# One graph convolution and two graph attention layers over 50000 edges

A Trainium2 kernel in raw Bass, and a series of changes to it. Each change is traced through the code, then its result is given.

The kernel keeps 3125 node rows in SBUF as 25 tiles of 128 and treats the edges as 104 groups of four 128-edge blocks. For the convolution, TensorE expands node rows to edges with one-hot matmuls, ScalarE scales them by the edge weights, Pool scatters them into `sup_d` by indirect DMA, and a later stage reloads and sums them into `SUP`. Each attention layer projects the rows, gathers source rows from `tab_d` into the four slots of `GATH`, scores the edges on VectorE and ScalarE, spills the rows, and then weighs and sums them per destination. The work is divided into stages, each with its own semaphores and PSUM tensors, and within a stage the engines are ordered by counted waits on those semaphores. Buffers such as `U`, `GATH`, `OHT` and `LBC` rotate over two or four slots, so each wait count is tied to a group number or a turn.

## The inputs

The reference program's inputs, by name, type and shape:

~~~text
x: float32 [3125, 256]
src: int32 [50000]
dst: int32 [50000]
edge_weight: float32 [50000]
L0_gnn_W: float32 [512, 256]
L0_gnn_b: float32 [256]
L1_gnn_Wl0: float32 [256, 256]
L1_gnn_Wr0: float32 [256, 256]
L1_gnn_att0: float32 [8, 32]
L1_gnn_b0: float32 [256]
L1_gnn_Wl1: float32 [256, 256]
L1_gnn_Wr1: float32 [256, 256]
L1_gnn_att1: float32 [8, 32]
L1_gnn_b1: float32 [256]
~~~

## The kernel

This version passes the check below. Parts that the changes do not touch are left out, as marked.

~~~python
import concourse.bass as bass
from concourse import mybir
from contextlib import ExitStack
FP32 = mybir.dt.float32
BF16 = mybir.dt.bfloat16
I32 = mybir.dt.int32
ALU = mybir.AluOpType
ACT = mybir.ActivationFunctionType
AX = mybir.AxisListType.X
P = 128
N, D, H, E = 3125, 256, 8, 50000
C = D // H
NT = -(-N // P)
NP = NT * P
TAIL = N - (NT - 1) * P
NB = -(-E // P)
EB = NB + 1
EP = EB * P
CHUNKS = P // H
NI = -(-(NB + NT - 1) // CHUNKS) * CHUNKS
RUN = NI // CHUNKS
G = 4
NG = NI // G
IR = NI // G
NJ = NT - 1
VS = EB // G + NJ
VD = NG + NJ
XW = D + H
RW = D + 2 * H
UW = D + 1
BIG = 1.0e30
NO_EDGE_DST = float(NP + 800)
NOWHERE = -5000.0
SKIP = 60000.0
PIECES = 5
SLOPE = 0.2
EPS = 1e-5
LAST_EDGES = E - (P - 1) * EB
# ... lines 39 to 47 left out
def build(nc, x, src, dst, edge_weight, W0, b0, gat, out):
    top = ExitStack()
    def sb(name, shape, dt):
        return top.enter_context(nc.sbuf_tensor(name, shape, dt))
    def dram(name, shape, dt):
        return nc.dram_tensor(name, shape, dt)
# ... lines 54 to 61 left out
    def stage():
# ... lines 63 to 70 left out
        def sem(name):
            sems.append(nc.alloc_semaphore(name=f"s{k}_{name}"))
            return sems[-1]
        ps = lambda name, shape: ctx.enter_context(nc.psum_tensor(f"p{k}_{name}", shape, FP32))
        return ctx, sem, ps
    with top:
# ... lines 77 to 95 left out
        X = sb("X", [P, NT * D], FP32)
        Xv = X[:, :].rearrange("p (t d) -> p t d", d=D)
        gath = sb("gath", [P, 4 * G * RW], FP32)
        GATH = gath[:, :].rearrange("p (s g w) -> p s g w", s=4, g=G)
        node = sb("node", [P, 3 * NT * RW // 2], FP32)
        TARGET = node[:, 0:NT * RW].rearrange("p (t w) -> p t w", t=NT)
        ACC = node[:, 0:NT * RW].rearrange("p (t w) -> p t w", t=NT)
        SUP = node[:, 0:NT * D].rearrange("p (t d) -> p t d", t=NT)
        DSTM = sb("DSTM", [P, NI], FP32)
        WGT = sb("WGT", [P, NI], FP32)
        RESET = sb("RESET", [P, NI], FP32)
        MASK = sb("MASK", [P, NI], FP32)
        START = sb("START", [P, NI], FP32)
        SRCI = sb("SRCI", [P, NI], I32)
        POSI = sb("POSI", [P, NI], I32)
        JROW = sb("JROW", [1, NI + 2 * P], I32)
        FIRST = sb("FIRST", [P, 2, P], FP32)
        arena = sb("arena", [P, 5 * NI * H + 8], FP32)
        SC = arena[:, 0:NI * H]
        SELF = arena[:, NI * H:2 * NI * H]
        EX = arena[:, 2 * NI * H:4 * NI * H]
        RST = arena[:, 4 * NI * H:5 * NI * H + 1]
        D1 = EX[:, 0:NI * H]
        FW = EX[:, NI * H:2 * NI * H]
        LBC = sb("LBC", [P, 2, G * P], BF16)
        OHT = sb("OHT", [P, 2, G * P], FP32)
        OH = sb("OH", [P, 2, G, P], FP32)
        work = sb("work", [P, 4 * G * XW], FP32)
        Z = work[:, 0:2 * G * XW].rearrange("p (s w) -> p s w", s=2)
        T = work[:, 2 * G * XW:].rearrange("p (s w) -> p s w", s=2)
        ctx, sem, ps = stage()
        with ctx:
            M = node[:, 0:NT * EB]
            CUM = arena[:, 0:NT * EB]
            tmp_w = work
            SIi = tmp_w[:, 0:EB].bitcast(I32)
            DIi = tmp_w[:, EB:2 * EB].bitcast(I32)
            WL = tmp_w[:, 2 * EB:3 * EB]
            SF = tmp_w[:, 3 * EB:4 * EB]
            DF = tmp_w[:, 4 * EB:5 * EB]
            PV = tmp_w[:, 5 * EB:6 * EB]
            BK = tmp_w[:, 6 * EB:7 * EB]
            POS = tmp_w[:, 7 * EB:8 * EB]
            JUNK = tmp_w[:, 8 * EB:9 * EB]
            small = ctx.enter_context(nc.sbuf_tensor("prep_small", [P, 400], FP32))
            PC = small[:, 0:1].bitcast(I32)
            RT = small[:, 8:8 + NT]
            CD = small[:, 40:40 + NT + NJ]
            OFF = small[:, 96:96 + NT]
            BI = small[:, 128:128 + 2 * NJ].bitcast(I32)
            BI2 = small[:, 176:176 + 2 * NJ].bitcast(I32)
            BND = small[:, 224:224 + 2 * NJ]
            VB = small[:, 344:344 + 2 * NJ]
            VBI = small[:, 176:176 + 2 * NJ].bitcast(I32)
            VBJ = small[:, 128:128 + 2 * NJ].bitcast(I32)
            JC = small[:, 280:280 + G + 2]
            JI = small[:, 296:296 + G + 2].bitcast(I32)
            BIX = small[:, 312:312 + G].bitcast(I32)
            BF = small[:, 320:320 + G]
# ... lines 155 to 157 left out
            LB16 = ctx.enter_context(nc.sbuf_tensor("loc16", [P, G, P], BF16))
            TI = FIRST[:, :, :].rearrange("p k v -> p (k v)").bitcast(I32)
# ... lines 160 to 169 left out
            with nc.Block() as block:
                @block.sync
                def _(sp):
# ... lines 173 to 177 left out
                    sp.dma_start(PC[1:P, :], dst[0:(P - 1) * EB].rearrange("(p c) -> p c", c=EB)[:, EB - 1:EB],
                                 allow_slow_non_contiguous=True).then_inc(loaded, 16)
                    sp.dma_start(Xv[:, 0:NT - 1, :], x[0:(NT - 1) * P, :].rearrange("(t p) d -> p t d", p=P)).then_inc(x_loaded, 16)
                    sp.dma_start(Xv[0:TAIL, NT - 1, :], x[(NT - 1) * P:N, :]).then_inc(x_loaded, 16)
                    sp.wait_ge(edges_ready, 1)
                    for arr, flat in ((SF, src_d), (DF, dst_d), (PV, prev_d), (WL, w_d)):
                        sp.dma_start(flat[:, :].rearrange("b q -> (b q)").rearrange("(p c) -> p c", c=EB), arr).then_inc(edges_stored, 16)
                    sp.dma_start(sup_d[E:E + P, :], arena[:, 0:UW]).then_inc(edges_stored, 16)
                    sp.dma_start(sup_d[E + P:EP, :], arena[0:EP - E - P, 0:UW]).then_inc(edges_stored, 16)
                    sp.wait_ge(edges_ready, 2)
                    sp.dma_start(pos_d[:, :].rearrange("b q -> (b q)").rearrange("(p c) -> p c", c=EB), POS).then_inc(edges_stored, 16)
                    sp.wait_ge(steps_ready, 3)
                    sp.dma_start(step_d[0, 0:NI].rearrange("(g p) -> p g", p=IR), JI[0:IR, 0:G],
                                 allow_slow_non_contiguous=True).then_inc(steps_stored, 16)
                    sp.dma_start(step_d[0, NI:].rearrange("(k p) -> p k", p=P), JI[:, G:G + 2],
                                 allow_slow_non_contiguous=True).then_inc(steps_stored, 16)
                    sp.wait_ge(steps_stored, 32)
                    sp.dma_start(JROW[0:1, :], step_d[:, :]).then_inc(steps_back, 16)
# ... lines 196 to 201 left out
                def _(pool):
                    IMP = dict(allow_small_or_imprecise_dtypes=True)
# ... lines 204 to 306 left out
                def _(pe):
                    pe.wait_ge(counts_ready, 1)
                    pe.matmul(psum_off[:, 0:NT], before[:, :], RT, start=True, stop=False)
                    pe.matmul(psum_off[:, 0:NT], ones[:, :], CD[:, 0:NT], start=False, stop=True)
                    pe.matmul(psum_bnd[:, 0:2 * NJ], ones[:, :], CD[:, 1:1 + 2 * NJ], start=True, stop=True).then_inc(sums_ready, 1)
                    pe.wait_ge(rows_ready, 1)
                    for k, row in enumerate((PV2, PS, PP, PW, RS, MK, NS)):
                        if k >= 4:
                            pe.wait_ge(evac, k - 3)
                        for g in range(G):
                            ins = pe.transpose(psum_tr[k % 4][:, g * IR:(g + 1) * IR], row[:, g, :], ident[0:IR, 0:IR])
                        ins.then_inc(trans, 1)
            with nc.Block() as block:
                scan_tr, scan_ev, ch2 = sem("scan_tr"), sem("scan_ev"), sem("ch2")
                res = sem("res")
                RX = arena[:, 0:NI * H].rearrange("p (r k h) -> p r k h", r=RUN, k=CHUNKS)
                @block.tensor
                def _(pe):
                    pe.wait_ge(res, 1)
                    for r in range(RUN):
                        b = r // 4
                        if b >= 4 and r % 4 == 0:
                            pe.wait_ge(scan_ev, b - 3)
                        ins = pe.transpose(psum_tr[b % 4][:, (r % 4) * P:(r % 4 + 1) * P],
                                           arena[:, r * P:(r + 1) * P], ident[:, :])
                        if r % 4 == 3 or r == RUN - 1:
                            ins.then_inc(scan_tr, 1)
                    pe.wait_ge(x_loaded, 32)
                @block.vector
                def _(dve):
                    link = Chain(dve, ch2)
                    dve.memset(RST[:, NI * H:], 0.0)
                    link(dve.tensor_copy(T[:, 0, 0:2 * P], TI))
                    link(dve.tensor_scalar(FIRST[:, :, :].rearrange("p k v -> p (k v)"), T[:, 0, 0:2 * P], float(P), None, ALU.mult))
                    dve.tensor_copy(RX, RESET[:, :].rearrange("p (k r) -> p r k", k=CHUNKS).unsqueeze(3).broadcast_to([P, RUN, CHUNKS, H])).then_inc(res, 1)
                    for b in range(-(-RUN // 4)):
                        n = min(4, RUN - 4 * b) * P
                        dve.wait_ge(scan_tr, b + 1)
                        dve.tensor_copy(RST[:, b * 4 * P:b * 4 * P + n], psum_tr[b % 4][:, 0:n]).then_inc(scan_ev, 1)
        ctx, sem, ps = stage()
        with ctx:
            U = gath[:, 0:4 * G * UW].rearrange("p (s g w) -> p s g w", s=4, g=G)
            expd = [ps(f"expd{k}", [P, 2, 512]) for k in range(2)]
            loc_in = [sem(f"loc_in{k}") for k in range(2)]
            hot_ready, exp_ready, u_ready, src_ready = sem("hot_ready"), sem("exp_ready"), sem("u_ready"), sem("src_ready")
            scattered = [sem(f"scattered{k}") for k in range(4)]
            turns = NG // 4
            with nc.Block() as block:
                def quads(eng, body):
                    body(0)
                    with eng.Fori(1, turns) as it:
                        body(it)
                @block.sync
                def _(sp):
                    def body(it):
                        for s in range(4):
                            q = 4 * it + s
                            if it is not 0 or s > 1:
                                sp.wait_ge(hot_ready, q - 1)
                            sp.dma_start(LBC[:, s % 2, :], loc_d[bass.ds(G * q, G), :].rearrange("g q -> (g q)").rearrange("(a n) -> a n", a=1)
                                         .broadcast_to([P, G * P])).then_inc(loc_in[s % 2], 16)
                    quads(sp, body)
                @block.vector
                def _(dve):
                    def body(it):
                        for s in range(4):
                            q = 4 * it + s
                            dve.wait_ge(loc_in[s % 2], 16 * (2 * it + s // 2 + 1))
                            if it is not 0 or s > 1:
                                dve.wait_ge(exp_ready, q - 1)
                            dve.tensor_scalar(OHT[:, s % 2, :], LBC[:, s % 2, :], iota_p[:, 0:1], None, ALU.is_equal).then_inc(hot_ready, 1)
                            if it is not 0:
                                dve.wait_ge(scattered[s], 64 * it)
                            dve.tensor_copy(U[:, s, :, D], SRCI[:, bass.ds(G * q, G)]).then_inc(src_ready, 1)
                    quads(dve, body)
                @block.tensor
                def _(pe):
                    def body(it):
                        for s in range(4):
                            q = 4 * it + s
                            pe.wait_ge(hot_ready, q + 1)
                            if it is not 0 or s > 1:
                                pe.wait_ge(u_ready, q - 1)
                            for g, j in enumerate(tiles_at(pe, G * q, G, NT - 1)):
                                ins = pe.matmul(expd[s % 2][:, g // 2, (g % 2) * D:(g % 2 + 1) * D], OHT[:, s % 2, g * P:(g + 1) * P],
                                                Xv[:, bass.ds(j, 1), :], start=True, stop=True)
                            ins.then_inc(exp_ready, 1)
                    quads(pe, body)
                @block.scalar
                def _(act):
                    def body(it):
                        for s in range(4):
                            q = 4 * it + s
                            act.wait_ge(exp_ready, q + 1)
                            if it is not 0:
                                act.wait_ge(scattered[s], 64 * it)
                            act.wait_ge(src_ready, q + 1)
                            for g in range(G):
                                ins = act.activation(U[:, s, g, 0:D], expd[s % 2][:, g // 2, (g % 2) * D:(g % 2 + 1) * D], ACT.Copy,
                                                     scale=WGT[:, bass.ds(G * q + g, 1)])
                            ins.then_inc(u_ready, 1)
                    quads(act, body)
                @block.gpsimd
                def _(pool):
                    for q in range(NG):
                        s = q % 4
                        pool.wait_ge(u_ready, q + 1)
                        pool.nop(nofuse=True)
                        for g in range(G):
                            pool.indirect_dma_start(sup_d[:, :], bass.IndirectOffsetOnAxis(POSI[:, G * q + g:G * q + g + 1], 0), U[:, s, g, :], None,
                                                    bounds_check=EP - 1, oob_is_err=False).then_inc(scattered[s], 16)
                    for s in range(4):
                        pool.wait_ge(scattered[s], 64 * turns)
        ctx, sem, ps = stage()
        with ctx:
            U = gath[:, 0:4 * G * UW].rearrange("p (s g w) -> p s g w", s=4, g=G)
            LS = ctx.enter_context(nc.sbuf_tensor("src_local", [P, 2, G], FP32))
            sums = [ps(f"sums{k}", [P, 512]) for k in range(4)]
            rows_in = [sem(f"rows_in{k}") for k in range(4)]
            cleared, loc_ready, hot_ready, sum_ready, added = (sem("cleared"), sem("loc_ready"), sem("hot_ready"),
# ... lines 427 to 429 left out
            with nc.Block() as block:
# ... lines 431 to 439 left out
                def _(sp):
                    def one(v, s, turn, past):
                        j = sp.value_load(JROW[0:1, bass.ds(NI + v, 1)], min_val=0, max_val=NJ)
                        m = group_of(v - j, EB // G - 1)
                        if past == 4:
                            sp.wait_ge(sum_ready, v - 3)
                        sp.dma_start(U[:, s], sup_rows[bass.ds(m, 1)].rearrange("a p g w -> (a p) g w")).then_inc(rows_in[s], 16)
                    visits(sp, one)
                @block.gpsimd
                def _(pool):
                    pool.memset(SUP, 0.0).then_inc(cleared, 1)
                @block.vector
                def _(dve):
                    def hots(v, s, turn, past):
                        dve.wait_ge(rows_in[s], 16 * (turn + 1))
                        if past >= 2:
                            dve.wait_ge(sum_ready, v - 1)
                        dve.tensor_tensor(LS[:, s % 2, :], U[:, s, :, D], FIRST[:, 0, bass.ds(v, 1)].broadcast_to([P, G]), ALU.subtract).then_inc(loc_ready, 1)
                        dve.wait_ge(loc_ready, v + 1)
                        dve.tensor_tensor(OH[:, s % 2], iota_row[:, :].unsqueeze(1).broadcast_to([P, G, P]),
                                          LS[:, s % 2, :].unsqueeze(2).broadcast_to([P, G, P]), ALU.is_equal).then_inc(hot_ready, 1)
                    def add(v, s, past):
                        j = dve.value_load(JROW[0:1, bass.ds(NI + v, 1)], min_val=0, max_val=NJ)
                        dve.wait_ge(sum_ready, v + 1)
                        if past:
                            dve.wait_ge(added, v)
                        dve.tensor_tensor(SUP[:, bass.ds(j, 1), :], SUP[:, bass.ds(j, 1), :], sums[s][:, 0:D].unsqueeze(1), ALU.add).then_inc(added, 1)
                    def one(v, s, turn, past):
                        hots(v, s, turn, past)
# ... lines 469 to 476 left out
                def _(pe):
                    def one(v, s, turn, past):
                        pe.wait_ge(hot_ready, v + 1)
                        if past == 4:
                            pe.wait_ge(added, v - 3)
                        for g in range(G):
                            ins = pe.matmul(sums[s][:, 0:D], OH[:, s % 2, g, :], U[:, s, g, 0:D], start=(g == 0), stop=(g == G - 1))
                        ins.then_inc(sum_ready, 1)
                    visits(pe, one)
        WB = sb("WB", [P, 4 * D], FP32)
        VEC = sb("VEC", [P, 3, D], FP32)
        STATS = sb("STATS", [P, NT, 8], FP32)
        MOM = sb("MOM", [P, NT, 2], FP32)
        RSTD = sb("RSTD", [P, NT, 2], FP32)
# ... lines 491 to 504 left out
        XS = gath[:, 0:8 * D].rearrange("p (s w) -> p s w", s=4)
        XT = gath[:, 8 * D:12 * D].rearrange("p (s w) -> p s w", s=2)
        def layernorm(dve, moments, rooted, chain, count, normed, summed=None):
            link = Chain(dve, chain, count)
            for t in range(NT):
# ... lines 510 to 524 left out
        with ctx:
# ... lines 526 to 530 left out
            O = work[:, 0:2 * D].rearrange("p (s d) -> p s d", s=2)
            with nc.Block() as block:
                @block.sync
                def _(sp):
                    sp.dma_start(WB[:, :].rearrange("p (k n) -> p k n", k=4), W0.rearrange("(k p) n -> p k n", p=P)).then_inc(w_in, 16)
                    sp.dma_start(VEC[:, 0, :], b0.rearrange("(a n) -> a n", a=1).broadcast_to([P, D])).then_inc(w_in, 16)
                    for k in range(PIECES):
                        sp.wait_ge(normed, k + 1)
                        sp.dma_start(x1_d[:, :].rearrange("(t p) d -> p t d", p=P)[:, piece(k)], Xv[:, piece(k)]).then_inc(stored, 16)
                    sp.wait_ge(stored, 16 * PIECES)
                @block.gpsimd
                def _(pool):
                    pool.memset(gath[:, 12 * D:], 0.0)
                    def one(t, s, turn):
                        if past(t, 4):
                            pool.wait_ge(transposed, t - 3)
                        pool.tensor_copy(XS[:, s, 0:D].unsqueeze(1), Xv[:, bass.ds(t, 1), :])
                        pool.tensor_copy(XS[:, s, D:2 * D].unsqueeze(1), SUP[:, bass.ds(t, 1), :]).then_inc(copied, 1)
                    lagged(pool, one, 0)
                @block.scalar
                def _(act):
                    def one(t, s, turn):
                        act.wait_ge(transposed, t + 1)
                        if past(t, 2):
                            act.wait_ge(product, t - 1)
                        act.activation(XT[:, s % 2, :], psum_t[s % 2][:, :], ACT.Copy).then_inc(evacuated, 1)
                    lagged(act, one, 0)
                    act.wait_ge(moments, 1)
                    act.activation(RSTD[:, :, 0], MOM[:, :, 1], ACT.Sqrt).then_inc(rooted, 1)
# ... lines 560 to 582 left out
                def _(dve):
                    dve.wait_ge(w_in, 32)
                    def one(q, s, turn):
                        s = s % 2
                        link = Chain(dve, chain, 2 * q)
                        dve.wait_ge(product, q + 1)
                        link(dve.tensor_tensor(O[:, s, :], psum_o[s][:, 0:D], VEC[:, 0, :], ALU.add))
                        dve.wait_ge(transposed, q + 1)
                        link(dve.scalar_tensor_tensor(Xv[:, bass.ds(q, 1), :], O[:, s, :].unsqueeze(1), 0.0, Xv[:, bass.ds(q, 1), :], ALU.max, ALU.add))
                    lagged(dve, one, 0)
                    layernorm(dve, moments, rooted, chain, 2 * NT, normed)
        for layer, (Wl, Wr, att, bias) in enumerate(gat):
            ctx, sem, ps = stage()
            with ctx:
# ... lines 597 to 605 left out
                LR = part(0, 8 * RW).rearrange("p (s k w) -> p s k w", s=4, k=2)
                LIN = part(12 * RW, 2 * D).rearrange("p (k w) -> p k w", k=2)
                ZR = part(12 * RW + 2 * D, 2 * D).rearrange("p (s w) -> p s w", s=2)
                S8 = part(12 * RW + 4 * D, 2 * H).rearrange("p (k w) -> p k w", k=2)
                with nc.Block() as block:
# ... lines 611 to 624 left out
                    def _(pool):
                        def copy(t, s):
                            if past(t, 4):
                                pool.wait_ge(transposed, t - 3)
                            pool.tensor_copy(XS[:, s, 0:D].unsqueeze(1), Xv[:, bass.ds(t, 1), :]).then_inc(copied, 1)
                        def one(t, s, turn):
                            if exists(t, 3):
                                copy(t + 3, (s + 3) % 4)
                        for t in range(3):
                            copy(t, t)
                        lagged(pool, one, 0)
                    @block.scalar
                    def _(act):
                        def evacuate(t, s):
                            act.wait_ge(transposed, t + 1)
                            if past(t, 2):
                                act.wait_ge(product, t - 1)
                            act.activation(XT[:, s % 2, 0:D], psum_t[s % 2][:, 0:D], ACT.Copy).then_inc(evacuated, 1)
                        def one(t, s, turn):
                            if exists(t, 1):
                                evacuate(t + 1, (s + 1) % 4)
                            if exists(t):
                                act.wait_ge(product, t + 1)
                                if past(t, 4):
                                    act.wait_ge(rows_stored[s], 16 * turn)
                                act.activation(LR[:, s, :, 0:D], psum_o[s % 2][:, :].rearrange("p (k d) -> p k d", k=2), ACT.Copy).then_inc(rows_copied, 1)
                            if exists(t, -2):
                                act.wait_ge(self_ready, t - 1)
# ... lines 653 to 678 left out
                    def _(dve):
                        dve.wait_ge(w_in, 64)
                        dve.tensor_scalar(VEC[:, 1, :], VEC[:, 2, :], SLOPE, None, ALU.mult).then_inc(att_ready, 1)
                        dve.wait_ge(att_ready, 1)
                        dve.tensor_scalar(VEC[:, 2, :], VEC[:, 2, :], 1.0 - SLOPE, None, ALU.mult).then_inc(att_ready, 1)
                        dve.wait_ge(att_ready, 2)
                        def one(t, s, turn):
                            now, prev = exists(t), past(t, 1)
                            o = (s - 1) % 4
                            if now:
                                dve.wait_ge(rows_copied, t + 1)
                                if prev:
                                    dve.wait_ge(relu_ready, t)
                                dve.tensor_tensor(LIN, LR[:, s, :, 0:D], VEC[:, 1, :].unsqueeze(1).broadcast_to([P, 2, D]),
                                                  ALU.mult).then_inc(lin_ready, 1)
                                if past(t, 2):
                                    dve.wait_ge(sums_ready, t - 1)
                                dve.tensor_tensor(ZR[:, s % 2, :], LR[:, s, 0, 0:D], LR[:, s, 1, 0:D], ALU.add).then_inc(z_ready, 1)
                            if prev:
                                if past(t, 2):
                                    dve.wait_ge(self_ready, t - 1)
                                else:
                                    dve.wait_ge(relu_ready, t)
                                dve.tensor_reduce(S8[:, 0, :], ZR[:, o % 2, :].rearrange("p (h c) -> p h c", c=C), AX, ALU.add)
                                dve.tensor_tensor(S8[:, 1, :], LR[:, o, 0, D:D + H], LR[:, o, 1, D:D + H], ALU.add).then_inc(sums_ready, 1)
                            if now:
                                dve.wait_ge(lin_ready, t + 1)
                                dve.tensor_reduce(LR[:, s, :, D:D + H], LIN.rearrange("p k (h c) -> p k h c", c=C), AX, ALU.add).then_inc(linear, 1)
                                dve.wait_ge(z_ready, t + 1)
                                dve.scalar_tensor_tensor(ZR[:, s % 2, :], ZR[:, s % 2, :], 0.0, VEC[:, 2, :], ALU.max, ALU.mult).then_inc(relu_ready, 1)
                            if prev:
                                dve.wait_ge(sums_ready, t)
                                dve.tensor_tensor(LR[:, o, 1, D + H:RW], S8[:, 0, :], S8[:, 1, :], ALU.add).then_inc(self_ready, 1)
                        lagged(dve, one, 1)
            ctx, sem, ps = stage()
            with ctx:
                expd = [ps(f"expd{k}", [P, G, 512]) for k in range(2)]
                loc_in = [sem(f"loc_in{k}") for k in range(2)]
                gathered = [sem(f"gathered{k}") for k in range(4)]
                spilled = [sem(f"spilled{k}") for k in range(4)]
                hot_ready, exp_ready, z_ready, self_ready, relu_ready, weighted, scored = (
                    sem("hot_ready"), sem("exp_ready"), sem("z_ready"), sem("self_ready"),
                    sem("relu_ready"), sem("weighted"), sem("scored"))
                turns = NG // 4
                with nc.Block() as block:
                    def quads(eng, body):
                        body(0)
                        with eng.Fori(1, turns) as it:
                            body(it)
                    @block.gpsimd
                    def _(pool):
                        for q in range(NG):
                            s = q % 4
                            if q >= 4:
                                pool.wait_ge(z_ready, q - 3)
                                pool.wait_ge(spilled[s], 16 * (q // 4))
                            pool.nop(nofuse=True)
                            for g in range(G):
                                pool.indirect_dma_start(GATH[:, s, g, 0:XW], None, tab_d[:, :],
                                                        bass.IndirectOffsetOnAxis(SRCI[:, G * q + g:G * q + g + 1], 0)).then_inc(gathered[s], 16)
                    @block.sync
                    def _(sp):
                        def spill(q, s, turn):
                            sp.wait_ge(gathered[s], 64 * (turn + 1))
                            sp.dma_start(spill_d[bass.ds(q, 1), :, :].rearrange("a p w -> (a p) w"), GATH[:, s].rearrange("p g w -> p (g w)")).then_inc(spilled[s], 16)
                        def body(it):
                            for s in range(4):
                                q = 4 * it + s
                                if not (it is 0 and s < 2):
                                    sp.wait_ge(hot_ready, q - 1)
                                sp.dma_start(LBC[:, s % 2, :], loc_d[bass.ds(G * q, G), :].rearrange("g q -> (g q)")
                                             .rearrange("(a n) -> a n", a=1).broadcast_to([P, G * P])).then_inc(loc_in[s % 2], 16)
                                if not (it is 0 and s < 2):
                                    ps_, turn = back(it, s, 2, 4)
                                    spill(q - 2, ps_, turn)
# ... lines 754 to 756 left out
                        for s in range(4):
                            sp.wait_ge(spilled[s], 16 * turns)
                    @block.tensor
                    def _(pe):
                        def body(it):
                            for s in range(4):
                                q = 4 * it + s
                                pe.wait_ge(hot_ready, q + 1)
                                if not (it is 0 and s < 2):
                                    pe.wait_ge(z_ready, q - 1)
                                    pe.wait_ge(self_ready, q - 1)
                                for g, j in enumerate(tiles_at(pe, G * q, G, NT - 1)):
                                    ins = pe.matmul(expd[s % 2][:, g, 0:RW], OHT[:, s % 2, g * P:(g + 1) * P],
                                                    TARGET[:, bass.ds(j, 1), :], start=True, stop=True)
                                ins.then_inc(exp_ready, 1)
                        quads(pe, body)
                    @block.vector
                    def _(dve):
                        Zv = Z.rearrange("p s (g w) -> p s g w", g=G)
                        Tv = T.rearrange("p s (g h c) -> p s g h c", g=G, h=H)
                        def hots(q, s2, turn2, first):
                            dve.wait_ge(loc_in[s2], 16 * (turn2 + 1))
                            if not first:
                                dve.wait_ge(exp_ready, q - 1)
                            dve.tensor_scalar(OHT[:, s2, :], LBC[:, s2, :], iota_p[:, 0:1], None, ALU.is_equal).then_inc(hot_ready, 1)
                        def add(q, s4, turn4, first):
                            dve.wait_ge(gathered[s4], 64 * (turn4 + 1))
                            dve.wait_ge(exp_ready, q + 1)
                            if not first:
                                dve.wait_ge(relu_ready, 2 * (q - 1))
                            dve.tensor_tensor(Zv[:, s4 % 2], expd[s4 % 2][:, :, 0:XW], GATH[:, s4, :, 0:XW], ALU.add).then_inc(z_ready, 1)
                        def score(q, s2):
                            dve.wait_ge(relu_ready, 2 * q + 2)
                            TR = Tv[:, s2, :, :, 0:C]
                            dve.tensor_tensor(TR, TR, VEC[:, 2, :].rearrange("p (h c) -> p h c", h=H).unsqueeze(1).broadcast_to([P, G, H, C]),
                                              ALU.mult).then_inc(weighted, 1)
                            dve.wait_ge(weighted, q + 1)
                            dve.tensor_reduce(SC[:, bass.ds(G * H * q, G * H)], T[:, s2, :].rearrange("p (g c) -> p g c", c=C + 1),
                                              AX, ALU.add).then_inc(scored, 1)
                        def body(it):
                            for s in range(4):
                                q = 4 * it + s
                                at0 = it is 0
                                hots(q, s % 2, 2 * it + s // 2, at0 and s < 2)
                                if not (at0 and s < 1):
                                    b, turn = back(it, s, 1, 4)
                                    add(q - 1, b, turn, at0 and s < 3)
                                if not (at0 and s < 2):
                                    score(q - 2, s % 2)
                        quads(dve, body)
                        add(NG - 1, 3, turns - 1, False)
                        score(NG - 2, 0)
                        score(NG - 1, 1)
                    @block.scalar
                    def _(act):
                        Zv = Z.rearrange("p s (g w) -> p s g w", g=G)
                        Tv = T.rearrange("p s (g h c) -> p s g h c", g=G, h=H)
                        def body(it):
                            for s in range(4):
                                q = 4 * it + s
                                act.wait_ge(z_ready, q + 1)
                                if not (it is 0 and s < 2):
                                    act.wait_ge(scored, q - 1)
                                act.activation(SELF[:, bass.ds(G * H * q, G * H)].rearrange("p (g h) -> p g h", g=G),
                                               expd[s % 2][:, :, XW:RW], ACT.Copy).then_inc(self_ready, 1)
                                act.activation(Tv[:, s % 2, :, :, 0:C], Zv[:, s % 2, :, 0:D].rearrange("p g (h c) -> p g h c", h=H),
                                               ACT.Relu).then_inc(relu_ready, 1)
                                act.activation(Tv[:, s % 2, :, :, C], Zv[:, s % 2, :, D:XW], ACT.Copy).then_inc(relu_ready, 1)
                        quads(act, body)
            ctx, sem, ps = stage()
            with ctx:
                psum_f = [ps(f"f{k}", [P, 512]) for k in range(4)]
                BANKS = -(-RUN // 4)
                HALF = BANKS // 2 * 4
                W = NI * H
                SM = ctx.enter_context(nc.sbuf_tensor(f"summary{layer}", [P, 8], FP32))
                CR = ctx.enter_context(nc.sbuf_tensor(f"carries{layer}", [P, 2], FP32))
                KH = ctx.enter_context(nc.sbuf_tensor(f"by_head{layer}", [H, 10, CHUNKS], FP32))
# ... lines 835 to 845 left out
                with nc.Block() as block:
# ... lines 847 to 881 left out
                    def _(pool):
                        pool.memset(ACC, 0.0)
                        pool.wait_ge(masked, 2)
                        for arr, add in ((SC, MASK), (SELF, START)):
                            arr3 = arr.rearrange("p (i h) -> p i h", h=H)
                            pool.tensor_tensor(arr3, arr3, add[:, :].unsqueeze(2).broadcast_to([P, NI, H]), ALU.add).then_inc(barred, 1)
# ... lines 888 to 908 left out
                    def _(act):
                        for dst_buf, full, done in ((D1, to_rows, rows_ev), (FW, to_cols, cols_ev)):
                            for b in range(BANKS):
                                n = min(4, RUN - 4 * b) * P
                                act.wait_ge(full, b + 1)
                                act.activation(dst_buf[:, b * 4 * P:b * 4 * P + n], psum_f[b % 4][:, 0:n], ACT.Copy).then_inc(done, 1)
                        EXv = EX.rearrange("p (i w) -> p i w", w=2 * H)
                        act.wait_ge(shifted, 2)
                        for k, arr in enumerate((SC, SELF)):
                            act.activation(EXv[:, :, k * H:(k + 1) * H], arr.rearrange("p (i h) -> p i h", h=H), ACT.Exp)
                    @block.sync
                    def _(sp):
                        SLOW = dict(allow_slow_non_contiguous=True)
# ... lines 922 to 934 left out
            with ctx:
                sums = [ps(f"sums{k}", [P, 512]) for k in range(4)]
                rows_in = [sem(f"rows_in{k}") for k in range(4)]
                LS = ctx.enter_context(nc.sbuf_tensor(f"dst_local{layer}", [P, 2, G], FP32))
                LD = ctx.enter_context(nc.sbuf_tensor(f"dst_visit{layer}", [P, 4, G], FP32))
# ... lines 940 to 943 left out
                PG = 2
                EXv = EX.rearrange("p (i w) -> p i w", w=2 * H)
                with nc.Block() as block:
                    def quads(eng, body):
                        body(0)
                        with eng.Fori(1, turns) as it:
                            body(it)
# ... lines 951 to 953 left out
                    def weigh(eng, s, g0, g1):
                        V = GATH[:, s, g0:g1, 0:D].rearrange("p g (h c) -> p g h c", h=H)
                        return eng.tensor_tensor(V, V, GATH[:, s, g0:g1, D:D + H].unsqueeze(3).broadcast_to([P, g1 - g0, H, C]), ALU.mult)
                    @block.sync
                    def _(sp):
                        def body(it):
                            for s in range(4):
                                v = 4 * it + s
                                j, q = visit(sp, v)
                                if it is not 0:
                                    sp.wait_ge(sum_ready, v - 3)
                                sp.dma_start(GATH[:, s].rearrange("p g w -> p (g w)"), spill_d[bass.ds(q, 1), :, :].rearrange("a p w -> (a p) w")).then_inc(rows_in[s], 16)
                        quads(sp, body)
                    @block.gpsimd
                    def _(pool):
                        def body(it):
                            for s in range(4):
                                pool.wait_ge(appended, 4 * it + s + 1)
                                weigh(pool, s, 0, PG).then_inc(weighted, 1)
                        quads(pool, body)
                    @block.scalar
                    def _(act):
                        def body(it):
                            for s in range(4):
                                v = 4 * it + s
                                j, q = visit(act, v)
                                if it is not 0:
                                    act.wait_ge(loc_ready, v - 3)
                                act.activation(LD[:, s, :], DSTM[:, bass.ds(G * q, G)], ACT.Copy).then_inc(dst_ready, 1)
                                act.wait_ge(rows_in[s], 16 * (it + 1))
                                act.activation(GATH[:, s, :, D:RW], EXv[:, bass.ds(G * q, G), :], ACT.Copy).then_inc(appended, 1)
                        quads(act, body)
# ... lines 986 to 1018 left out
                        def body(it):
                            for s in range(4):
                                v = 4 * it + s
                                hots(v, s, it, it is 0 and s < 2)
                                if not (it is 0 and s < 2):
                                    add(v - 2, (s - 2) % 4, it is 0 and s < 3)
# ... lines 1025 to 1028 left out
            with ctx:
                XL = EX[:, 0:NT * D].rearrange("p (t d) -> p t d", d=D)
                x1_in = sem("x1_in")
                SW = work[:, 0:NT * H].rearrange("p (t h) -> p t h", h=H)
                DN = work[:, NT * H:2 * NT * H].rearrange("p (t h) -> p t h", h=H)
# ... lines 1034 to 1039 left out
                with nc.Block() as block:
                    @block.sync
                    def _(sp):
                        for k in range(PIECES):
                            sp.dma_start(XL[:, piece(k)], tab_d[:, 0:D].rearrange("(t p) d -> p t d", p=P)[:, piece(k)]).then_inc(rows_in[k], 16)
                        if layer == len(gat) - 1:
                            sp.dma_start(X1, x1_d[:, :].rearrange("(t p) d -> p t d", p=P)).then_inc(x1_in, 16)
                            sp.wait_ge(x1_in, 16)
                    @block.gpsimd
                    def _(pool):
                        pool.wait_ge(chain, 2)
                        for k in range(PIECES):
                            pool.wait_ge(rows_in[k], 16)
                            pool.tensor_tensor(split(XL[:, piece(k)]), split(XL[:, piece(k)]), by_head(SW[:, piece(k)]), ALU.mult).then_inc(own_ready, 1)
                        for k in range(PIECES):
                            pool.wait_ge(gelu_ready, k + 1)
                            pool.tensor_tensor(Xv[:, piece(k)], Xv[:, piece(k)], XL[:, piece(k)], ALU.add)
                    @block.vector
                    def _(dve):
# ... lines 1059 to 1064 left out
                        for k in range(PIECES):
                            Y = XL[:, piece(k)]
# ... lines 1067 to 1071 left out
                    def _(act):
                        for k in range(PIECES):
                            act.wait_ge(gelu_in, k + 1)
                            act.activation(XL[:, piece(k)], XL[:, piece(k)], ACT.Gelu).then_inc(gelu_ready, 1)
# ... lines 1076 to 1080 left out
                def _(sp):
                    for k in range(PIECES):
                        sp.wait_ge(normed, k + 1)
                        t0, t1 = k * (NT // PIECES), min((k + 1) * (NT // PIECES), NT - 1)
                        sp.dma_start(out[t0 * P:t1 * P, :].rearrange("(t p) d -> p t d", p=P), Xv[:, t0:t1, :]).then_inc(stored, 16)
                    sp.dma_start(out[(NT - 1) * P:N, :], Xv[0:TAIL, NT - 1, :]).then_inc(stored, 16)
                    sp.wait_ge(stored, 16 * (PIECES + 1))
                @block.vector
                def _(dve):
                    layernorm(dve, moments, rooted, chain, 0, normed, summed)
                @block.gpsimd
                def _(pool):
                    for k in range(PIECES):
                        pool.tensor_tensor(Xv[:, piece(k)], Xv[:, piece(k)], X1[:, piece(k)], ALU.add).then_inc(summed, 1)
                @block.scalar
                def _(act):
                    act.wait_ge(moments, 1)
                    act.activation(RSTD[:, :, 0], MOM[:, :, 1], ACT.Sqrt).then_inc(rooted, 1)
_INS = ['x', 'src', 'dst', 'edge_weight', 'L0_gnn_W', 'L0_gnn_b', 'L1_gnn_Wl0', 'L1_gnn_Wr0', 'L1_gnn_att0', 'L1_gnn_b0',
        'L1_gnn_Wl1', 'L1_gnn_Wr1', 'L1_gnn_att1', 'L1_gnn_b1']
def kernel(**inputs):
# ... lines 1102 to 1106 left out
    for name in _INS:
        a = np.ascontiguousarray(inputs[name])
        arrays[f"in_{name}"] = a
        ins.append(nc.dram_tensor(f"in_{name}", a.shape, mybir.dt.from_np(a.dtype), kind="ExternalInput").ap())
    out = nc.dram_tensor("out_0", (N, D), FP32, kind="ExternalOutput").ap()
# ... lines 1112 to 1116 left out
~~~

## The check

Each version is built for the chip and then run in the instruction-level simulator with its race detector on. The run must end, and the outputs must be finite and agree with the reference within bounds. A version can fail by a data race (a PSUM bank conflict among them), a semaphore race, a deadlock, NaN or inf, wrong values, a read of memory that it has not written, or a refusal by the build. The simulator fills memory that was never written with NaN and refuses most reads of bytes that still belong to an earlier tile.

## Change 1, to the kernel above

~~~diff
--- before.py
+++ after.py
@@ -331,7 +331,6 @@
                                            arena[:, r * P:(r + 1) * P], ident[:, :])
                         if r % 4 == 3 or r == RUN - 1:
                             ins.then_inc(scan_tr, 1)
-                    pe.wait_ge(x_loaded, 32)
                 @block.vector
                 def _(dve):
                     link = Chain(dve, ch2)
~~~

The change removes the tensor engine's `pe.wait_ge(x_loaded, 32)` at the end of the block that transposes `RX` into `psum_tr`. Two things are to be checked: whether both DMA loads into `Xv` are ordered before the next stage's matmuls into `expd` that read it, and whether every increment of `x_loaded` has landed before the stage that owns the semaphore closes.

SP issues two loads into `Xv`, each with `.then_inc(x_loaded, 16)`: tiles 0 to 23 on 128 partitions, and tile 24 on `TAIL` = 53. In the next stage PE waits on `hot_ready` and, from group 2, on `u_ready`. DVE increments `hot_ready` after `loc_in`, which counts loads of `loc_d`. Neither count contains a load of `x`.

The two increments take `x_loaded` to 16 and then to 32. SP's later printed waits, such as `sp.wait_ge(steps_stored, 32)`, count other transfers or steps of other engines. The Trainium skill's page on DMA says that completion is not FIFO per issuing engine, and those waits do not count `x_loaded`.

The deleted line held PE inside the stage until 32. Without it the stage can close and reset its semaphores while the tail load's increment is still to land. That is a semaphore race on `x_loaded`. The close precedes the first matmul into `expd`, so this fault is met before that matmul reads `Xv`.

Verdict: it fails with a semaphore race.

Result: the version failed with a semaphore race.

~~~text
SemaphoreRace: Pool (I-471) clears semaphore 102:s1_x_loaded from 32 to 0 but is not ordered after these increments of it, which may then land after it:
  SP (I-61) (incremented it to 32)
~~~

## Change 2, to the kernel above

~~~diff
--- before.py
+++ after.py
@@ -123,6 +123,7 @@
         work = sb("work", [P, 4 * G * XW], FP32)
         Z = work[:, 0:2 * G * XW].rearrange("p (s w) -> p s w", s=2)
         T = work[:, 2 * G * XW:].rearrange("p (s w) -> p s w", s=2)
+        GIDX = sb("GIDX", [P, 4, G], I32)
         ctx, sem, ps = stage()
         with ctx:
             M = node[:, 0:NT * EB]
@@ -348,7 +349,7 @@
             U = gath[:, 0:4 * G * UW].rearrange("p (s g w) -> p s g w", s=4, g=G)
             expd = [ps(f"expd{k}", [P, 2, 512]) for k in range(2)]
             loc_in = [sem(f"loc_in{k}") for k in range(2)]
-            hot_ready, exp_ready, u_ready, src_ready = sem("hot_ready"), sem("exp_ready"), sem("u_ready"), sem("src_ready")
+            hot_ready, exp_ready, u_ready, idx_ready = sem("hot_ready"), sem("exp_ready"), sem("u_ready"), sem("idx_ready")
             scattered = [sem(f"scattered{k}") for k in range(4)]
             turns = NG // 4
             with nc.Block() as block:
@@ -377,7 +378,8 @@
                             dve.tensor_scalar(OHT[:, s % 2, :], LBC[:, s % 2, :], iota_p[:, 0:1], None, ALU.is_equal).then_inc(hot_ready, 1)
                             if it is not 0:
                                 dve.wait_ge(scattered[s], 64 * it)
-                            dve.tensor_copy(U[:, s, :, D], SRCI[:, bass.ds(G * q, G)]).then_inc(src_ready, 1)
+                            dve.tensor_copy(U[:, s, :, D], SRCI[:, bass.ds(G * q, G)])
+                            dve.tensor_copy(GIDX[:, s, :], POSI[:, bass.ds(G * q, G)]).then_inc(idx_ready, 1)
                     quads(dve, body)
                 @block.tensor
                 def _(pe):
@@ -400,7 +402,7 @@
                             act.wait_ge(exp_ready, q + 1)
                             if it is not 0:
                                 act.wait_ge(scattered[s], 64 * it)
-                            act.wait_ge(src_ready, q + 1)
+                            act.wait_ge(idx_ready, q + 1)
                             for g in range(G):
                                 ins = act.activation(U[:, s, g, 0:D], expd[s % 2][:, g // 2, (g % 2) * D:(g % 2 + 1) * D], ACT.Copy,
                                                      scale=WGT[:, bass.ds(G * q + g, 1)])
@@ -716,8 +718,8 @@
                 loc_in = [sem(f"loc_in{k}") for k in range(2)]
                 gathered = [sem(f"gathered{k}") for k in range(4)]
                 spilled = [sem(f"spilled{k}") for k in range(4)]
-                hot_ready, exp_ready, z_ready, self_ready, relu_ready, weighted, scored = (
-                    sem("hot_ready"), sem("exp_ready"), sem("z_ready"), sem("self_ready"),
+                hot_ready, exp_ready, idx_ready, z_ready, self_ready, relu_ready, weighted, scored = (
+                    sem("hot_ready"), sem("exp_ready"), sem("idx_ready"), sem("z_ready"), sem("self_ready"),
                     sem("relu_ready"), sem("weighted"), sem("scored"))
                 turns = NG // 4
                 with nc.Block() as block:
@@ -727,15 +729,15 @@
                             body(it)
                     @block.gpsimd
                     def _(pool):
-                        for q in range(NG):
-                            s = q % 4
-                            if q >= 4:
-                                pool.wait_ge(z_ready, q - 3)
-                                pool.wait_ge(spilled[s], 16 * (q // 4))
-                            pool.nop(nofuse=True)
-                            for g in range(G):
-                                pool.indirect_dma_start(GATH[:, s, g, 0:XW], None, tab_d[:, :],
-                                                        bass.IndirectOffsetOnAxis(SRCI[:, G * q + g:G * q + g + 1], 0)).then_inc(gathered[s], 16)
+                        def body(it):
+                            for s in range(4):
+                                q = 4 * it + s
+                                pool.wait_ge(idx_ready, q + 1)
+                                pool.nop(nofuse=True)
+                                for g in range(G):
+                                    pool.indirect_dma_start(GATH[:, s, g, 0:XW], None, tab_d[:, :],
+                                                            bass.IndirectOffsetOnAxis(GIDX[:, s, g:g + 1], 0)).then_inc(gathered[s], 16)
+                        quads(pool, body)
                     @block.sync
                     def _(sp):
                         def spill(q, s, turn):
@@ -811,7 +813,7 @@
                     def _(act):
                         Zv = Z.rearrange("p s (g w) -> p s g w", g=G)
                         Tv = T.rearrange("p s (g h c) -> p s g h c", g=G, h=H)
-                        def body(it):
+                        def body(it, ahead=True):
                             for s in range(4):
                                 q = 4 * it + s
                                 act.wait_ge(z_ready, q + 1)
@@ -822,7 +824,16 @@
                                 act.activation(Tv[:, s % 2, :, :, 0:C], Zv[:, s % 2, :, 0:D].rearrange("p g (h c) -> p g h c", h=H),
                                                ACT.Relu).then_inc(relu_ready, 1)
                                 act.activation(Tv[:, s % 2, :, :, C], Zv[:, s % 2, :, D:XW], ACT.Copy).then_inc(relu_ready, 1)
-                        quads(act, body)
+                                if ahead:
+                                    act.wait_ge(gathered[s], 64 * (it + 1))
+                                    act.wait_ge(spilled[s], 16 * (it + 1))
+                                    act.activation(GIDX[:, s, :], SRCI[:, bass.ds(G * (q + 4), G)], ACT.Copy).then_inc(idx_ready, 1)
+                        for s in range(4):
+                            act.activation(GIDX[:, s, :], SRCI[:, G * s:G * (s + 1)], ACT.Copy).then_inc(idx_ready, 1)
+                        body(0)
+                        with act.Fori(1, turns - 1) as it:
+                            body(it)
+                        body(turns - 1, ahead=False)
             ctx, sem, ps = stage()
             with ctx:
                 psum_f = [ps(f"f{k}", [P, 512]) for k in range(4)]
~~~

The change adds an index buffer `GIDX`, fills it in the scatter and gather stages, and makes the gather a `Fori` loop that reads it behind `idx_ready`. Two things are to be checked: whether `idx_ready` implies that `add` and `spill` have finished with `GATH[:, s]` before its next gather, and whether the scatter stage's `idx_ready` also covers the write of `U[:, s, :, D]`.

ACT fills slots 0 to 3 before `body(0)`, which brings `idx_ready` to 4. For group q it first waits for `z_ready` at q + 1, which `add` raises after reading `GATH[:, s4, :, 0:XW]`. It then waits for `gathered[s]` at 64 * (it + 1), four gathers of 16 per turn, so the gathers that read the slot's old indices have landed, and for `spilled[s]` at 16 * (it + 1). Only then does it copy group q + 4's indices, making `idx_ready` q + 5, the exact value for which Pool's next gather into that slot waits. Both readers are finished. The spill of q needs `hot_ready` at q + 1 and `gathered[s]`, which need no ACT work of group q or later, so no circle forms. Increments total 4 + 25 * 4 = 104, and the last copy ends at column 415 of 416.

In the scatter stage DVE writes `U[:, s, :, D]`, then `GIDX`, whose copy increments `idx_ready`. The `GIDX` copy comes after the `U` write on VectorE's in-order queue and its increment fires at its completion, so the `U` write has landed by its increment. ACT waits for q + 1 before raising `u_ready`, on which Pool's scatter waits.

Verdict: it passes the check.

Result: the version passed the check.

## Change 3, on top of change 2

~~~diff
--- before.py
+++ after.py
@@ -410,13 +410,15 @@
                     quads(act, body)
                 @block.gpsimd
                 def _(pool):
-                    for q in range(NG):
-                        s = q % 4
-                        pool.wait_ge(u_ready, q + 1)
-                        pool.nop(nofuse=True)
-                        for g in range(G):
-                            pool.indirect_dma_start(sup_d[:, :], bass.IndirectOffsetOnAxis(POSI[:, G * q + g:G * q + g + 1], 0), U[:, s, g, :], None,
-                                                    bounds_check=EP - 1, oob_is_err=False).then_inc(scattered[s], 16)
+                    def body(it):
+                        for s in range(4):
+                            q = 4 * it + s
+                            pool.wait_ge(u_ready, q + 1)
+                            pool.nop(nofuse=True)
+                            for g in range(G):
+                                pool.indirect_dma_start(sup_d[:, :], bass.IndirectOffsetOnAxis(GIDX[:, s, g:g + 1], 0), U[:, s, g, :], None,
+                                                        bounds_check=EP - 1, oob_is_err=False).then_inc(scattered[s], 16)
+                    quads(pool, body)
                     for s in range(4):
                         pool.wait_ge(scattered[s], 64 * turns)
         ctx, sem, ps = stage()
@@ -729,15 +731,15 @@
                             body(it)
                     @block.gpsimd
                     def _(pool):
-                        def body(it):
-                            for s in range(4):
-                                q = 4 * it + s
-                                pool.wait_ge(idx_ready, q + 1)
-                                pool.nop(nofuse=True)
-                                for g in range(G):
-                                    pool.indirect_dma_start(GATH[:, s, g, 0:XW], None, tab_d[:, :],
-                                                            bass.IndirectOffsetOnAxis(GIDX[:, s, g:g + 1], 0)).then_inc(gathered[s], 16)
-                        quads(pool, body)
+                        for q in range(NG):
+                            s = q % 4
+                            if q >= 4:
+                                pool.wait_ge(z_ready, q - 3)
+                                pool.wait_ge(spilled[s], 16 * (q // 4))
+                            pool.nop(nofuse=True)
+                            for g in range(G):
+                                pool.indirect_dma_start(GATH[:, s, g, 0:XW], None, tab_d[:, :],
+                                                        bass.IndirectOffsetOnAxis(SRCI[:, G * q + g:G * q + g + 1], 0)).then_inc(gathered[s], 16)
                     @block.sync
                     def _(sp):
                         def spill(q, s, turn):
~~~

The change turns the scatter into a `Fori` loop indexed by `GIDX` and returns the gather to an unrolled loop indexed by `SRCI`. Two things are to be checked: whether `GIDX[:, s, :]` holds group `q`'s `POSI` entries from `u_ready` until its scatters finish, and whether the gather's waits on `z_ready` and `spilled[s]` protect `GATH[:, s]` and let ACT's retained waits complete.

DVE copies `POSI` into `GIDX[:, s, :]` and raises `idx_ready`; ACT waits for q + 1 before raising `u_ready`, on which Pool's scatters wait. DVE rewrites the slot only after `scattered[s]` reaches 64 * it, four DMAs of 16 per turn. The entries hold.

Gather q waits for `z_ready` at q - 3 and `spilled[s]` at 16 * (q // 4), so `add` and `spill` of group q - 4 have finished with the slot. ACT's waits can complete, since group q's gather and spill do not need ACT's tail of that group.

ACT still writes `GIDX[:, 0, :]`, first from `SRCI` columns 0 to 3 before `body(0)`, and next from columns 16 to 19 in group 0. Between them it waits for `z_ready` 1, `gathered[0]` 64 and `spilled[0]` 16. These rest on gather 0, which has no wait, on `loc_in`, `hot_ready` and `exp_ready`; none follows an ACT increment. The Trainium skill's page on ScalarE says that back-to-back ACTIVATEs overlap, so issue order proves no completion. The two writes race. A chip would not be harmed, because Pool's gather now indexes by `SRCI`.

Verdict: it fails with a data race.

Result: the version failed with a data race.

~~~text
RaceCondition: Single-core race (core 0)
WRITE(GIDX) without proper synchronization with prior op WRITE(GIDX) which is Activation instruction #518, but this WRITE is only synchronized with Activation instructions through #517.
Prior Instruction I-5393 : ACT Activation out=[dt.int32@GIDX_set:[[16, 128], [1, 4]]] in=[dt.int32@SRCI_set:[[416, 128], [1, 4]], 0, 1, 0] func=ActivationFunctionType.Copy  update:S[s6_idx_ready]++1
Current Instruction I-5403 : ACT Activation wait:S[s6_spilled0]>=16 out=[dt.int32@GIDX_set:[[16, 128], [1, 4]]] in=[dt.int32@SRCI_set+16:[[416, 128], [1, 4]], 0, 1, 0] func=ActivationFunctionType.Copy  update:S[s6_idx_ready]++1
~~~

## Change 4, on top of change 2

~~~diff
--- before.py
+++ after.py
@@ -410,13 +410,15 @@
                     quads(act, body)
                 @block.gpsimd
                 def _(pool):
-                    for q in range(NG):
-                        s = q % 4
-                        pool.wait_ge(u_ready, q + 1)
-                        pool.nop(nofuse=True)
-                        for g in range(G):
-                            pool.indirect_dma_start(sup_d[:, :], bass.IndirectOffsetOnAxis(POSI[:, G * q + g:G * q + g + 1], 0), U[:, s, g, :], None,
-                                                    bounds_check=EP - 1, oob_is_err=False).then_inc(scattered[s], 16)
+                    def body(it):
+                        for s in range(4):
+                            q = 4 * it + s
+                            pool.wait_ge(u_ready, q + 1)
+                            pool.nop(nofuse=True)
+                            for g in range(G):
+                                pool.indirect_dma_start(sup_d[:, :], bass.IndirectOffsetOnAxis(GIDX[:, s, g:g + 1], 0), U[:, s, g, :], None,
+                                                        bounds_check=EP - 1, oob_is_err=False).then_inc(scattered[s], 16)
+                    quads(pool, body)
                     for s in range(4):
                         pool.wait_ge(scattered[s], 64 * turns)
         ctx, sem, ps = stage()
~~~

The change turns the unrolled scatter into a `Fori` loop whose indirect DMAs take their row indices from `GIDX` instead of `POSI`. Two things are to be checked: whether `u_ready` implies that DVE's copy of group `q`'s `POSI` entries into `GIDX[:, s, :]` is complete, and whether `scattered[s]` keeps every later write of that slot, the gather stage's included, behind the DMAs reading it.

DVE copies `SRCI` into `U[:, s, :, D]` and then four columns of `POSI`, from `G * q`, into `GIDX[:, s, :]`. The second copy carries `.then_inc(idx_ready, 1)`, so q + 1 marks its completion for group q. ACT passes `act.wait_ge(idx_ready, q + 1)` before its four activations; the last raises `u_ready`, and Pool waits for `u_ready` at q + 1. The DMAs read finished entries. `body(0)` and the 25 trips of `Fori(1, turns)` cover q = 0 to 103. The copy is exact for rows up to `EP - 1` = 50175.

Each turn of a slot issues four DMAs of 16, which is 64. At turn `it` DVE waits for `scattered[s]` at 64 * it before it overwrites the slot. Pool cannot yet have issued that turn's DMAs, since their `u_ready` follows this very copy, so 64 * it means that every earlier DMA has landed. After the loop Pool waits for 64 * 26 = 1664 on all four slots before leaving the block. ACT next writes `GIDX` in the gather stage, a later block.

Verdict: it passes the check.

Result: the version passed the check.
